# A change to a kernel

A Trainium2 kernel in raw Bass. Each change is traced through the code before it is run; then its result is given, and at the end why.

## The inputs

From the reference program:

~~~python
kernel_name = 'mk_sandwich_d2_jaxref_r8_cc8d99'
~~~

The reference program's inputs, by name, type and shape:

~~~text
L0_attn_hidden_states: float32 [2, 512, 512]
L0_attn_Wq: float32 [4096, 512]
L0_attn_Wk: float32 [1024, 512]
L0_attn_Wv: float32 [1024, 512]
L0_attn_Wo: float32 [512, 4096]
L0_ffn_lora_A: float32 [8, 16, 512]
L0_ffn_lora_B: float32 [8, 512, 16]
L0_ffn_W: float32 [512, 512]
L0_ffn_bias: float32 [512]
L0_ffn_lora_weights: float32 [8]
L1_attn_Wq: float32 [512, 4096]
L1_attn_bq: float32 [4096]
L1_attn_Wk: float32 [512, 4096]
L1_attn_bk: float32 [4096]
L1_attn_Wv: float32 [512, 4096]
L1_attn_bv: float32 [4096]
L1_attn_Wo: float32 [4096, 512]
L1_attn_bo: float32 [512]
L1_attn_gq: float32 [128]
L1_attn_gk: float32 [128]
L1_ffn_w1: float32 [1376, 512]
L1_ffn_w3: float32 [1376, 512]
L1_ffn_w2: float32 [512, 1376]
L1_ffn_lora_A1: float32 [16, 512]
L1_ffn_lora_B1: float32 [1376, 16]
L1_ffn_lora_A3: float32 [16, 512]
L1_ffn_lora_B3: float32 [1376, 16]
L1_ffn_lora_A2: float32 [16, 1376]
L1_ffn_lora_B2: float32 [512, 16]
~~~

## The kernel

This version passes the check below. Parts that the changes do not touch are left out, as marked.

~~~python
from contextlib import ExitStack
import concourse.bass as bass
from concourse import mybir
ALU = mybir.AluOpType
ACT = mybir.ActivationFunctionType
AXX = mybir.AxisListType.X
F32 = mybir.dt.float32
F32R = mybir.dt.float32r
P = 128
B, S, D = 2, 512, 512
T = B * S
TT = T // P
TB = S // P
C = D // P
HD = 128
NH = 32
GH = 4
NG = NH // GH
SLOTS = GH * B
TILES = SLOTS * TB
# ... lines 21 to 28 left out
TURN, EVAC, PV, OUT = 2, 3, 7, 8
TAIL = OUT + TILES
def steps_of(*items):
    by = {}
    for step, item in sorted(items, key=lambda x: x[0]):
        by.setdefault(step, []).append(item)
    return by
def in_order(by):
    return [x for step in sorted(by) for x in by[step]]
FIRST_BANK0 = [("k", 0), ("v", 0), ("vt", 0), ("q", 0)]
# ... lines 39 to 58 left out
QK = ("q", "k")
def any_use(x):
    return True
def of_qk(x):
# ... lines 63 to 65 left out
class Before:
    def __init__(self, first_bank, first_work):
        self.order, self.work_order = first_bank, first_work
    def done(self, x, kind=any_use):
        return sum(map(kind, self.order[:self.order.index(x) + 1]))
    def parity(self, x, kind=any_use):
        return (self.done(x, kind) - kind(x)) % 2
    def work_done(self, x):
        return self.work_order.index(x) + 1
class Body:
    def __init__(self, i, first, last, bank, bank_next, work, work_next, before):
        self.i, self.first, self.last = i, first, last
        self.bank_at = steps_of(*bank, *([] if last else bank_next))
        self.work_at = steps_of(*work, *([] if last else work_next))
        self.order = in_order(self.bank_at)
        self.work_order = in_order(self.work_at)
        self.whole = in_order(steps_of(*bank, *bank_next))
        self.n_work = len(work) + len(work_next)
        self.before = before
        self.next_work = {x for _, x in work_next}
        self.prev = before if first else Body(i - 1, True, False, bank, bank_next, work, work_next, before)
    def start(self, kind=any_use):
        return self.i * sum(map(kind, self.whole)) + sum(map(kind, self.before.order))
    def done(self, x, kind=any_use):
        return self.start(kind) + sum(map(kind, self.order[:self.order.index(x) + 1]))
    def parity(self, x, kind=any_use):
        return sum(map(kind, self.order[:self.order.index(x)])) % 2
# ... lines 93 to 96 left out
    def uses(self, n):
# ... lines 98 to 100 left out
    def lagged(self, n, of=TILES):
        return n < of and (n >= 0 or not self.first)
    def steps(self):
        return range(TAIL if self.last else TILES)
    def slot_at(self, n, lag):
        slot, t = divmod(n - lag, TB)
        return slot if t == 0 and self.lagged(slot, SLOTS) else None
def wait_past(engine, sem, m, per, count):
    if m.first and not (isinstance(count, int) and count > 0):
        return
    engine.wait_ge(sem, m.i * per + count)
class Split:
    def __init__(self, hi, lo):
        self.hi, self.lo = hi, lo
    def __getitem__(self, at):
        return Split(self.hi[at], self.lo[at])
    @property
    def passes(self):
        return self.hi, self.lo
def product(nc, out, left, right, first=True, last=True):
    nc.tensor.matmul(out, left.hi, right.lo, start=first, stop=False, skip_group_check=True)
    nc.tensor.matmul(out, left.lo, right.hi, start=False, stop=False, skip_group_check=True)
    return nc.tensor.matmul(out, left.hi, right.hi, start=False, stop=last, skip_group_check=True)
def rest(engine, out, full, hi):
    return engine.tensor_tensor(out, full, hi.bitcast(F32), ALU.subtract)
class Program:
    def __init__(self, nc, a):
        self.nc, self.a = nc, a
    def sb(self, ctx, name, shape, dt=F32):
        return ctx.enter_context(self.nc.sbuf_tensor(name, shape, dt))
    def split(self, ctx, name, shape):
        return Split(self.sb(ctx, name + "_hi", shape, F32R), self.sb(ctx, name + "_lo", shape, F32R))
# ... lines 133 to 136 left out
    def banks(self, ctx, name, n):
        return [ctx.enter_context(self.nc.psum_tensor(f"{name}{i}", [P, 512], F32)) for i in range(n)]
    def sem(self, ctx, name):
        return ctx.enter_context(self.nc.semaphore(name))
class RowNorms:
    def __init__(self, p, ctx, ctx0, name, rounds, half):
        self.half = half
        self.stats = p.sb(ctx, f"{name}_stats", [P, rounds, TT, 6])
        self.mean_var = p.sb(ctx, f"{name}_mean_var", [P, rounds, TT, 2])
        self.var = p.sb(ctx, f"{name}_var", [P, rounds, TT])
        self.rstd = p.sb(ctx, f"{name}_rstd", [P, rounds, TT])
        self.bias = p.sb(ctx, f"{name}_bias", [P, rounds, TT])
        sems = lambda what: [p.sem(ctx0, f"{name}_{what}{r}") for r in range(rounds)]
        self.measured, self.rooted, self.biased, self.normed = map(sems, "measured rooted biased normed".split())
    def sums(self, dve, r, t, rows):
        dve.bn_stats(self.stats[:, r, t], rows).then_inc(self.measured[r], 1)
    def spread(self, dve, *tiles):
        for r, t in tiles:
            dve.wait_ge(self.measured[r], 3 * t + 1)
            dve.bn_aggr(self.mean_var[:, r, t], self.stats[:, r, t]).then_inc(self.measured[r], 1)
        for r, t in tiles:
            dve.wait_ge(self.measured[r], 3 * t + 2)
            dve.tensor_scalar(self.var[:, r, t:t + 1], self.mean_var[:, r, t, 1:2], LN_EPS, None, ALU.add)\
                .then_inc(self.measured[r], 1)
    def root(self, pool, r, t):
        pool.wait_ge(self.measured[r], 3 * t + 3)
        pool.tensor_tensor(self.rstd[:, r, t:t + 1], self.var[:, r, t:t + 1], self.half[:, 0:1], ALU.pow)\
            .then_inc(self.rooted[r], 1)
    def center(self, dve, r, t):
        dve.wait_ge(self.rooted[r], t + 1)
        dve.scalar_tensor_tensor(self.bias[:, r, t:t + 1], self.mean_var[:, r, t, 0:1], -1.0,
                                 self.rstd[:, r, t:t + 1], ALU.mult, ALU.mult).then_inc(self.biased[r], 1)
    def scaled(self, act, r, t, out, rows):
# ... lines 170 to 175 stand in the diff
    L = f"l{layer}"
    tables = ((BANK0, BANK0_NEXT, WORK0, WORK0_NEXT, Before(FIRST_BANK0, FIRST_WORK0)) if causal
              else (BANK1, BANK1_NEXT, WORK1, WORK1_NEXT, Before(FIRST_BANK1, FIRST_WORK1)))
    before = tables[-1]
    HI = ("vt",) if causal else ("v", "tq", "tk")
    def of_hi(x):
        return x[0] in HI
    width = [(t + 1) * P if causal else S for t in range(TB)]
    with ExitStack() as ctx:
        sb = lambda n, s, dt=F32: p.sb(ctx, f"{L}_{n}", s, dt)
        split = lambda n, s: p.split(ctx, f"{L}_{n}", s)
        sem = lambda n: p.sem(ctx0, f"{L}_{n}")
        score = p.banks(ctx, f"{L}_score", 2)
        turned = p.banks(ctx, f"{L}_turned", 2)
        pv_bank, = p.banks(ctx, f"{L}_pv", 1)
        out_bank, = p.banks(ctx, f"{L}_out", 1)
        general = p.banks(ctx, f"{L}_general", 2)
        NPR = 4
        probs = sb("probs", [P, NPR, S])
        probsT = split("probsT", [P, TB, S])
        qT = split("qT", [P, 2, S])
        kT = split("kT", [P, 2, S])
        oT = split("oT", [P, S])
        w_out = split("w_out", [P, 2, D])
        stage = sb("stage", [P, 2, 512])
        negtop = sb("negtop", [P, TILES])
        total = sb("total", [P, TILES])
        inv = sb("inv", [P, TILES])
        s_score, s_negtop, s_exp, s_inv, s_norm, s_turn, s_turn_hi, s_turn_lo = map(
            sem, "score negtop exp inv norm turn turn_hi turn_lo".split())
        s_pv, s_o_hi, s_o_lo, s_out, s_added = map(sem, "pv o_hi o_lo out added".split())
        s_bank, s_bank_hi, s_free = map(sem, "bank bank_hi bank_free".split())
        s_stage = [sem("stage_even"), sem("stage_odd")]
        s_w_hi, s_w = sem("w_hi"), sem("w")
        s_const, s_zero = sem("const"), sem("zero")
        if causal:
            trig = sb("trig", [P, 4, S])
            mask_raw = sb("mask_raw", [P, P])
            mask = sb("mask", [P, P], F32R)
            ident_r = sb("ident_r", [P, P], F32R)
            s_mask = sem("mask")
            rope = sb("rope", [P, 2, 2, S])
            v_turn = sb("v_turn", [P, S])
            v = split("v", [P, B, TB * HD])
            w_q = split("w_q", [P, 2, C * HD])
            w_k = split("w_k", [P, C * HD])
            w_v = split("w_v", [P, C * HD])
            z = rope[:, 1]
            norms = RowNorms(p, ctx, ctx0, "first_norm", 1, half)
            s_x, s_x_turn, s_x_hi, s_x_lo = [sem("x_in0"), sem("x_in1")], sem("x_turn"), sem("x_hi"), sem("x_lo")
            s_rope_swap, s_rope_sin, s_rope_add, s_rope_hi, s_rope_lo = map(
                sem, "rope_swap rope_sin rope_add rope_hi rope_lo".split())
        else:
            y = sb("y", [P, B, 2, TB, GH * HD])
            v = split("v", [P, TB, GH * HD])
            w_q = split("w_q", [P, C, GH * HD])
            w_k = split("w_k", [P, C, GH * HD])
            w_v = split("w_v", [P, C, GH * HD])
# ... lines 234 to 240 left out
            s_sq, s_var, s_rrms, s_yn, s_gain = map(sem, "sq var rrms yn gain".split())
            s_bq, s_bk, s_bv, s_bo = map(sem, "bq bk bv bo".split())
        def w_dest(x):
            kind, j = x
            if kind == "wo":
                return w_out[:, j % 2]
            w = {"wq": w_q, "wk": w_k, "wv": w_v}[kind]
            if causal:
                return w[:, j % 2] if kind == "wq" else w[:, :]
            return w[:, j]
        def w_source(x, group):
            kind, j = x
            if kind == "wo" or (causal and kind == "wq"):
                return a[f"{L}_{kind}"][group * GH + j % GH]
            return a[f"{L}_{kind}"][group] if causal else a[f"{L}_{kind}"][group * C + j]
# ... lines 256 to 258 left out
        def loop(engine, body):
            body(Body(0, True, False, *tables))
            with engine.Fori(1, NG - 1) as i:
                body(Body(i, False, False, *tables))
            body(Body(NG - 1, False, True, *tables))
        block = ctx.enter_context(nc.Block())
        AHEAD, WEIGHTS_AT = 2, 6
        def columns(t):
            return slice(t * P, (t + 1) * P)
        def x_turned(t):
            return turned[t % 2][:].rearrange("p (c t) -> p c t", c=C)
        @block.sync
        def _(sp):
            if causal:
                for b in range(B):
                    rows = slice(b * TB, (b + 1) * TB)
                    sp.dma_start(acc[:, rows], x_rows[:, rows]).then_inc(s_x[b], 16)
            def load(k, group, x, free):
                if free is not None:
                    sp.wait_ge(s_w, free)
                sp.dma_start(stage[:, k % 2], w_source(x, group)).then_inc(s_stage[k % 2], 16)
            for k, x in enumerate(before.work_order):
                load(k, 0, x, k - 1 if k >= 2 else None)
                if k == 1 and causal:
                    sp.dma_start(trig[:], a["trig"]).then_inc(s_const, 16)
                    sp.dma_start(mask_raw[:], a["mask"]).then_inc(s_const, 16)
                if k == 1 and not causal:
                    sp.dma_start(b_qk[:, 0], a["l1_bq"][0:1].to_broadcast([P, GH * HD])).then_inc(s_bq, 16)
                    sp.dma_start(b_qk[:, 1], a["l1_bk"][0:1].to_broadcast([P, GH * HD])).then_inc(s_bk, 16)
                    sp.dma_start(gains[:, 0:1], a["l1_gq"]).then_inc(s_const, 16)
                    sp.dma_start(gains[:, 1:2], a["l1_gk"]).then_inc(s_const, 16)
                    sp.dma_start(b_v_all[:], a["l1_bv"]).then_inc(s_const, 16)
                    sp.dma_start(acc[:, 0], a["l1_bo"].to_broadcast([P, D])).then_inc(s_bo, 16)
            def body(m):
# ... lines 293 to 306 left out
        def _(pe):
            def bank_use(x, m, part=range(C)):
# ... lines 309 to 311 left out
                bank = general[m.parity(x)]
# ... lines 313 to 325 left out
                elif causal:
                    w = {"q": ("wq", x[1]), "k": ("wk", 0), "v": ("wv", 0)}[kind]
                    if 0 in part:
                        own = m is before or x not in (("q", 1), ("k", 1), ("v", 1))
                        pe.wait_ge(s_w, (m if own else m.prev).work_done(w))
                    batch = x[1] // GH if kind == "q" else x[1]
# ... lines 332 to 345 left out
            def halves(x, n):
                return causal and x[0] != "vt" and n > 0
# ... lines 348 to 458 left out
            def rope_swap(x, m):
                r, count = m.parity(x, of_qk), m.done(x, of_qk)
                act.wait_ge(s_bank, m.done(x))
                if m is not before:
                    act.wait_ge(s_rope_add, count - 2)
                bank, h = general[m.parity(x)], HD // 2
                act.activation(rope[0:h, r, 1], bank[h:HD, :], ACT.Copy)
                act.activation(rope[h:HD, r, 1], bank[0:h, :], ACT.Copy).then_inc(s_rope_swap, 1)
            def rope_hi(x, m):
                act.wait_ge(s_rope_add, m.done(x, of_qk))
                to = qT.hi[:, x[1] % 2] if x[0] == "q" else kT.hi[:, x[1]]
                act.activation(to, rope[:, m.parity(x, of_qk), 0], ACT.Copy).then_inc(s_rope_hi, 1)
# ... lines 471 to 507 left out
            def exponentials(m, n):
                t = n % TB
                act.wait_ge(s_negtop, m.i * TILES + n + 1)
                wait_past(act, s_turn, m, TILES, n - NPR + 1)
                act.activation(probs[:, n % NPR, 0:width[t]], score[n % 2][:, 0:width[t]], ACT.Exp,
                               bias=negtop[:, n:n + 1], accum_out=total[:, n:n + 1]).then_inc(s_exp, 1)
# ... lines 514 to 555 left out
        def _(dve):
            def bank_use(x, m):
# ... lines 558 to 562 left out
                if causal and kind in QK:
# ... lines 564 to 568 left out
                    last = dve.tensor_tensor(rope[:, r, 0], bank[:], trig[:, 2 * (kind == "q")], ALU.mult)
# ... lines 570 to 577 left out
                elif kind == "tk":
                    last = dve.scalar_tensor_tensor(kT.lo[:, x[1] % 2], bank[:], gains[:, 2:3],
                                                    kT.hi[:, x[1] % 2].bitcast(F32), ALU.mult, ALU.subtract)
                else:
# ... lines 582 to 584 left out
                    last = dve.tensor_tensor(y[:, x[1], r, x[2]], bank[:], b_qk[:, r], ALU.add)
# ... lines 586 to 632 left out
            def add_rows(m, j):
                slot, t = divmod(j % TILES, TB)
                row = slot // GH * TB + t
                wait_past(dve, s_out, m, TILES, j + 1)
                dve.tensor_tensor(acc[:, row], out_of(m, j)[:], acc[:, row], ALU.add).then_inc(s_added, 1)
# ... lines 638 to 674 left out
            def work(x, m, k):
                w0 = m.work_start() if m is not before else 0
                pool.wait_ge(s_w_hi, w0 + k + 1)
                rest(pool, w_dest(x).lo, stage[:, k % 2], w_dest(x).hi).then_inc(s_w, 1)
            def rope_add(x, m):
                r, count = m.parity(x, of_qk), m.done(x, of_qk)
                pool.wait_ge(s_rope_swap, count)
                pool.tensor_tensor(rope[:, r, 1], rope[:, r, 1], trig[:, 2 * (x[0] == "q") + 1], ALU.mult)\
                    .then_inc(s_rope_sin, 1)
                pool.wait_ge(s_rope_sin, count)
                pool.wait_ge(s_free, m.done(x))
                pool.tensor_tensor(rope[:, r, 0], rope[:, r, 0], rope[:, r, 1], ALU.add).then_inc(s_rope_add, 1)
            def rope_lo(x, m):
                r = m.parity(x, of_qk)
                pool.wait_ge(s_rope_hi, m.done(x, of_qk))
                hi, lo = (qT.hi[:, x[1] % 2], qT.lo[:, x[1] % 2]) if x[0] == "q" else (kT.hi[:, x[1]], kT.lo[:, x[1]])
                rest(pool, lo, rope[:, r, 0], hi).then_inc(s_rope_lo, 1)
# ... lines 692 to 744 left out
def linear_phase(p, ctx0, xT, acc, ident, half, x_rows, kept):
    nc, a = p.nc, p.a
    NR = 8 * RK
    ATTN, LIN_IN, LIN_OUT, NEXT_IN = range(4)
    AT = {"attn": 0, "add": 1, "lin_in": 2, "turn": 3, "rows": 4, "take": 5, "lin_out": 6, "add_out": 7,
          "next_in": 8, "turn_next": 9}
    WEIGHTS_AT = 2
    with ExitStack() as ctx:
        sb = lambda n, s, dt=F32: p.sb(ctx, f"lin_{n}", s, dt)
        split = lambda n, s: p.split(ctx, f"lin_{n}", s)
        sem = lambda n: p.sem(ctx0, f"lin_{n}")
        x = sb("x", [P, TT, D])
        z, z_next = sb("z", [P, 2, D]), sb("z_next", [P, 2, D])
        w_raw, a_raw, b_raw = sb("w_raw", [P, C, D]), sb("a_raw", [NR, D]), sb("b_raw", [NR, D])
        mix, bias, whole = sb("mix", [NR, 1]), sb("bias", [P, D]), sb("whole", [P, C, D])
        la, lb, w = split("la", [NR, D]), split("lb", [NR, D]), split("w", [P, C, D])
        merge, rows = p.banks(ctx, "lin_merge", 2), p.banks(ctx, "lin_rows", 2)
        turned, turned_next = p.banks(ctx, "lin_turned", 2), p.banks(ctx, "lin_turned_next", 2)
        norms = RowNorms(p, ctx, ctx0, "lin_norm", 4, half)
        s_x = [sem("x_in0"), sem("x_in1")]
        s_a, s_b, s_w, s_bias = sem("a_in"), sem("b_in"), sem("w_in"), sem("bias_in")
        s_scaled, s_hi, s_lo, s_merged, s_whole, s_w_hi, s_w_lo, s_rows, s_taken = map(
            sem, "scaled hi lo merged whole w_hi w_lo rows taken".split())
        s_add, s_add_out, s_turn, s_x_hi, s_x_lo, s_turn_next, s_next_hi, s_next_lo, s_kept = map(
            sem, "add add_out turn x_hi x_lo turn_next next_hi next_lo kept".split())
        block = ctx.enter_context(nc.Block())
# ... lines 771 to 775 left out
        steps = range(TT + AT["turn_next"])
# ... lines 777 to 853 left out
                for t in tiles_at(step, "add"):
# ... lines 855 to 893 left out
                for t in tiles_at(step, "rows"):
# ... lines 895 to 933 left out
def swiglu_phase(p, ctx0, xT, xT_words, acc, ident, half, kept, out_rows):
# ... lines 935 to 937 left out
    AT = {"attn": 0, "add": 1, "ffn_in": 2, "turn": 3}
# ... lines 939 to 942 left out
    with ExitStack() as ctx:
        sb = lambda n, s, dt=F32: p.sb(ctx, f"ffn_{n}", s, dt)
        split = lambda n, s: p.split(ctx, f"ffn_{n}", s)
        sem = lambda n: p.sem(ctx0, f"ffn_{n}")
# ... lines 947 to 958 left out
        rows = p.banks(ctx, "ffn_rows", TB)
        norms = RowNorms(p, ctx, ctx0, "ffn_norm", 3, half)
        s_x = [sem("x_in0"), sem("x_in1")]
        s_side = sem("side_in")
        s_tile = [sem("tile_even"), sem("tile_odd")]
        s_raw = [[sem(f"{w}_{k}") for k in ("even", "odd")] for w in ("w1", "w3", "w2")]
        s_tile_hi, s_tile_lo, s_merged, s_whole, s_w_hi, s_w_lo = map(
            sem, "tile_hi tile_lo merged whole w_hi w_lo".split())
        s_h1, s_h3, s_gate, s_gated, s_g_hi, s_g_lo, s_used, s_rows, s_taken = map(
            sem, "h1 h3 gate gated g_hi g_lo used rows taken".split())
        s_add, s_turn, s_x_hi, s_x_lo, s_kept, s_out_add, s_stored = map(
            sem, "add turn x_hi x_lo kept out_add stored".split())
        s_back = [sem("x_back0"), sem("x_back1")]
        block = ctx.enter_context(nc.Block())
        weights = w1, w3, w2
# ... lines 974 to 1149 left out
        def _(dve):
# ... lines 1151 to 1154 left out
            def whole(o):
                for j in range(3):
                    k = 3 * o + j
                    dve.wait_ge(s_raw[j][o % 2], 16 * (o // 2 + 1))
                    dve.wait_ge(s_merged, k + 1)
                    dve.tensor_tensor(raw(j, o), merge[k % 2][:], raw(j, o), ALU.add).then_inc(s_whole, 1)
            def norm_steps(steps):
                for step in steps:
                    if step == SIDE_AT:
                        dve.wait_ge(s_tile_hi, 1)
                        dve.scalar_tensor_tensor(side[32:64], side_raw[32:64], 2.0, side[32:64].bitcast(F32),
                                                 ALU.mult, ALU.subtract).then_inc(s_tile_lo, 1)
# ... lines 1167 to 1179 left out
                    for t in tiles_at(step, "turn"):
                        dve.wait_ge(s_x_hi, t + 1)
                        rest(dve, xT.lo[:, :, cols(t)], by_chunk(rows[t % TB]), xT.hi[:, :, cols(t)])\
                            .then_inc(s_x_lo, 1)
# ... lines 1184 to 1187 left out
            def add_out(t):
                dve.wait_ge(norms.normed[FFN_OUT], t + 1)
                x_t = x_back[t // TB][t % TB]
                dve.tensor_tensor(x_t, x_t, acc[:, t], ALU.add).then_inc(s_out_add, 1)
            norm_steps(FIRST)
            for b in range(B):
                for o in range(HT):
# ... lines 1195 to 1215 left out
                    dve.tensor_tensor(gated[b], h3[:], gate[b], ALU.mult).then_inc(s_gated, 1)
                    dve.wait_ge(s_g_hi, n + 1)
                    rest(dve, gT.lo[:, n % 2], gated[b], gT.hi[:, n % 2]).then_inc(s_g_lo, 1)
# ... lines 1219 to 1229 left out
        def _(pool):
            def whole_lo(o):
                for j in range(3):
                    pool.wait_ge(s_w_hi, 3 * o + j + 1)
                    rest(pool, weights[j].lo[:, o], raw(j, o), weights[j].hi[:, o]).then_inc(s_w_lo, 1)
            def norm_steps(steps):
                for step in steps:
                    if step == WHOLE_LO_AT:
                        whole_lo(0)
                    for t in tiles_at(step, "add"):
                        pool.wait_ge(s_x[t // TB], 16)
                        pool.wait_ge(norms.normed[ATTN], t + 1)
                        pool.tensor_tensor(x[:, t], x[:, t], acc[:, t], ALU.add).then_inc(s_add, 1)
                    for t in tiles_at(step, "attn"):
                        norms.root(pool, ATTN, t)
                    for t in tiles_at(step, "ffn_in"):
                        norms.root(pool, FFN_IN, t)
            norm_steps(FIRST)
            for o in range(HT):
                if o + 1 < HT:
                    whole_lo(o + 1)
                norm_steps(LATER.get(o, ()))
            for t in range(TT):
                norms.root(pool, FFN_OUT, t)
def build(nc, a, out):
    p = Program(nc, a)
    with ExitStack() as ctx:
        ident = p.sb(ctx, "ident", [P, P])
        half = p.sb(ctx, "half", [P, TB * GH])
        acc = p.sb(ctx, "acc", [P, TT, D])
        xT, xT_words = p.split_and_words(ctx, "xT", [P, C, T])
        made = p.sem(ctx, "made")
        x_rows = a["x"].rearrange("(t p) d -> p t d", p=P)
        out_rows = out.rearrange("(t p) d -> p t d", p=P)
        kept = nc.dram_tensor("x_kept", [T, D], F32, kind="Internal").ap().rearrange("(t p) d -> p t d", p=P)
        with nc.Block() as block:
            @block.gpsimd
            def _(pool):
                pool.memset(ident[:], 0.0).then_inc(made, 1)
                pool.wait_ge(made, 1)
                pool.affine_select(out=ident[:], in_=ident[:], compare_op=ALU.not_equal, fill=1.0, base=0,
# ... lines 1271 to 1277 stand in the diff
def layout(v):
    import numpy as np
    f = {k: np.asarray(x) for k, x in v.items()}
    tall = lambda w, n: w.T.reshape(C, P, n, HD).transpose(2, 1, 0, 3).reshape(n, P, C * HD)
    wide = lambda w: w.reshape(C, P, NG, GH * HD).transpose(2, 0, 1, 3).reshape(NG * C, P, GH * HD)
    inv_freq = (1.0 / np.float32(10000.0) ** (np.arange(0, HD, 2, dtype=np.float32) / np.float32(HD)))
    angle = np.arange(S, dtype=np.float32)[None, :] * inv_freq.astype(np.float32)[:, None]
    c, s = np.cos(angle), np.sin(angle)
    ahead = np.arange(P)[None, :] > np.arange(P)[:, None]
    out = {
        "x": f["L0_attn_hidden_states"].reshape(T, D),
        "l0_wq": tall(f["L0_attn_Wq"], NH), "l0_wk": tall(f["L0_attn_Wk"], NG), "l0_wv": tall(f["L0_attn_Wv"], NG),
        "l0_wo": f["L0_attn_Wo"].T.reshape(NH, HD, D),
        "trig": np.stack([x * k for k in (1.0, SCALE) for x in (np.concatenate([c, c]), np.concatenate([-s, s]))], 1),
        "mask": np.where(ahead, MASKED, 0.0),
        "l0_w": f["L0_ffn_W"].T, "l0_a": f["L0_ffn_lora_A"].reshape(8 * RK, D),
        "l0_b": f["L0_ffn_lora_B"].transpose(0, 2, 1).reshape(8 * RK, D), "l0_bias": f["L0_ffn_bias"].reshape(1, D),
        "l0_mix": f["L0_ffn_lora_weights"].reshape(8, 1),
        "l1_wq": wide(f["L1_attn_Wq"]), "l1_wk": wide(f["L1_attn_Wk"]), "l1_wv": wide(f["L1_attn_Wv"]),
        "l1_wo": f["L1_attn_Wo"].reshape(NH, HD, D),
        "l1_bq": f["L1_attn_bq"].reshape(NG, GH * HD), "l1_bk": f["L1_attn_bk"].reshape(NG, GH * HD),
        "l1_bv": f["L1_attn_bv"].reshape(NH, HD).T, "l1_bo": f["L1_attn_bo"].reshape(1, D),
        "l1_gq": f["L1_attn_gq"].reshape(HD, 1), "l1_gk": f["L1_attn_gk"].reshape(HD, 1),
    }
    def padded(w):
        return np.concatenate([w, np.zeros((w.shape[0], HP - HID), w.dtype)], axis=1)
    def thrice(w):
        three = np.zeros((3, 32, w.shape[1]), w.dtype)
        three[:, :RK] = w
        return three.reshape(96, w.shape[1])
# ... lines 1308 to 1326 left out
~~~

## The check

Each version is built for the chip and then run in the instruction-level simulator with its race detector on. The run must end, and the outputs must be finite and agree with the reference within bounds. A version can fail by a data race, a semaphore race, a deadlock, NaN or inf, wrong values, a read of memory that it has not written, or a refusal by the build. The simulator fills memory that was never written with NaN and refuses most reads of bytes that still belong to an earlier tile.

## Change 1, to the kernel above

~~~diff
--- before.py
+++ after.py
@@ -170,6 +170,485 @@
         act.wait_ge(self.biased[r], t + 1)
         act.activation(out, rows, ACT.Identity, bias=self.bias[:, r, t:t + 1], scale=self.rstd[:, r, t:t + 1])\
             .then_inc(self.normed[r], 1)
+GROUP_USES = {"q": SLOTS, "pv": SLOTS, "k": B, "v": B, "vt": B}
+class Uses:
+    def __init__(self, at, before):
+        self.at, self.before = at, before
+        self.whole = [x for n, x in sorted((n, x) for n, x in at if n < TILES)]
+        self.late = [x for n, x in at if x[1] < 0]
+class Weights:
+    def __init__(self, at, before):
+        self.at, self.before = at, before
+        self.whole = [x for n, x in sorted(at)]
+class Group:
+    def __init__(self, i, first, last, uses, weights, end):
+        self.i, self.first, self.last = i, first, last
+        self.table, self.weights, self.end = uses, weights, end
+        at = [(n, x) for n, x in uses.at if (x[1] >= 0 or not first) and
+              (n < TILES and x[1] < GROUP_USES[x[0]] if last else n < TILES)]
+        if last:
+            at += [(n + TILES, (x[0], x[1] + GROUP_USES[x[0]])) for n, x in uses.at if x[1] < 0]
+        self.order = [x for n, x in sorted(at)]
+        self.uses_at = steps_of(*at)
+        self.loads_at = steps_of(*[(n, x) for n, x in weights.at if not (last and x[2])])
+        self.loads = in_order(self.loads_at)
+    def start(self, kind=any_use):
+        skipped = 0 if self.first else sum(map(kind, self.table.late))
+        return self.i * sum(map(kind, self.table.whole)) + sum(map(kind, self.table.before)) - skipped
+    def own(self, x):
+        return x in self.order
+    def done(self, x, kind=any_use):
+        if x in self.order:
+            return self.start(kind) + sum(map(kind, self.order[:self.order.index(x) + 1]))
+        if self.first:
+            return sum(map(kind, self.table.before[:self.table.before.index(x) + 1]))
+        whole, earlier = self.table.whole, (x[0], x[1] + GROUP_USES[x[0]])
+        n = whole.index(earlier)
+        assert all(y in whole[:n] for y in self.table.late)
+        return self.start(kind) + sum(map(kind, whole[:n + 1])) - sum(map(kind, whole))
+    def parity(self, x, kind=any_use):
+        fixed = sum(map(kind, self.table.before)) - (0 if self.first else sum(map(kind, self.table.late)))
+        return (fixed + sum(map(kind, self.order[:self.order.index(x)]))) % 2
+    def load_start(self):
+        return self.i * len(self.weights.whole) + len(self.weights.before)
+    def loaded(self, kind, head):
+        if (kind, head, 0) in self.weights.whole:
+            return self.load_start() + self.weights.whole.index((kind, head, 0)) + 1
+        if self.first:
+            return self.weights.before.index((kind, head, 0)) + 1
+        return self.load_start() - len(self.weights.whole) + self.weights.whole.index((kind, head, 1)) + 1
+    def loaded_next(self, kind, head):
+        return self.load_start() + self.weights.whole.index((kind, head, 1)) + 1
+    def lagged(self, n, of=TILES):
+        return n < of and (n >= 0 or not self.first)
+    def steps(self):
+        return range(self.end if self.last else TILES)
+    def slot_at(self, n, lag):
+        slot, t = divmod(n - lag, TB)
+        return slot if t == 0 and self.lagged(slot, SLOTS) else None
+class FirstUses:
+    first = True
+    def __init__(self, order):
+        self.order = order
+    def done(self, x, kind=any_use):
+        return sum(map(kind, self.order[:self.order.index(x) + 1]))
+    def parity(self, x, kind=any_use):
+        return (self.done(x, kind) - kind(x)) % 2
+NORM_LAG, BLOCK_LAG, MOVE_LAG, LAND_LAG, PV_LAG, OUT_LAG = 1, 2, 5, 9, 11, 12
+END0 = TILES + OUT_LAG
+PER_MOVE = TB * TB * 16
+USES0 = ([(4 * s - 4, ("q", s)) for s in range(1, SLOTS + 1)]
+         + [(n, (kind, b)) for b, at in ((1, (6, 9, 14)), (2, (18, 21, 26))) for kind, n in zip(("k", "v", "vt"), at)]
+         + [((4 * s + PV_LAG) % TILES, ("pv", s - SLOTS * (4 * s + PV_LAG >= TILES))) for s in range(SLOTS)])
+LOADS0 = ([(4 * h + 1, ("wo", h, 0)) for h in range(GH)] + [(7, ("wk", 0, 1)), (11, ("wv", 0, 1))]
+          + [(4 * h + 15, ("wq", h, 1)) for h in range(GH)])
+FIRST_LOADS0 = [("wk", 0, 0), ("wv", 0, 0)] + [("wq", h, 0) for h in range(GH)]
+def of_turned(x):
+    return x[0] in ("vt", "pv")
+def grouped_attention(p, ctx0, xT, acc, ident, half, x_rows):
+    nc, a = p.nc, p.a
+    before = FirstUses(FIRST_BANK0)
+    uses, weights = Uses(USES0, FIRST_BANK0), Weights(LOADS0, FIRST_LOADS0)
+    width = [(t + 1) * P for t in range(TB)]
+    with ExitStack() as ctx:
+        sb = lambda n, s, dt=F32: p.sb(ctx, f"l0_{n}", s, dt)
+        split = lambda n, s: p.split(ctx, f"l0_{n}", s)
+        sem = lambda n: p.sem(ctx0, f"l0_{n}")
+        score = p.banks(ctx, "l0_score", 2)
+        out_bank = p.banks(ctx, "l0_out", TB)
+        general = p.banks(ctx, "l0_general", 2)
+        NPR = 4
+        probs = sb("probs", [P, NPR, S])
+        blocks = sb("blocks", [P, 2, TB, TB, P])
+        with ExitStack() as early:
+            moved = p.sb(early, "l0_moved", [P, 2, TB, TB, P])
+        probsT_lo = sb("probsT_lo", [P, 2, TB, TB, P], F32R)
+        probsT_hi = sb("probsT_hi", [P, TB, TB, P], F32R)
+        qT = split("qT", [P, 2, S])
+        kT = split("kT", [P, B, S])
+        oT = split("oT", [P, 2, S])
+        w_out = split("w_out", [P, GH, D])
+        w_q = split("w_q", [P, GH, C * HD])
+        w_k = split("w_k", [P, C * HD])
+        w_v = split("w_v", [P, C * HD])
+        v = split("v", [P, B, TB * HD])
+        v_turn = sb("v_turn", [P, S])
+        w_raw = sb("w_raw", [P, 2, 512])
+        trig = sb("trig", [P, 4, S])
+        mask = sb("mask", [P, S])
+        rope = sb("rope", [P, 2, 2, S])
+        negtop = sb("negtop", [P, TILES])
+        total = sb("total", [P, TILES])
+        inv = sb("inv", [P, TILES])
+        z = rope[:, 1]
+        x_turn = out_bank[0:2]
+        norms = RowNorms(p, ctx, ctx0, "first_norm", 1, half)
+        s_score, s_negtop, s_exp, s_inv, s_norm, s_block = map(sem, "score negtop exp inv norm block".split())
+        s_move = [sem("move_even"), sem("move_odd")]
+        s_land_hi, s_land_lo = sem("land_hi"), sem("land_lo")
+        s_bank, s_bank_hi, s_free, s_out, s_added = map(sem, "bank bank_hi bank_free out added".split())
+        s_raw = [sem("raw_even"), sem("raw_odd")]
+        s_w_hi, s_w = sem("w_hi"), sem("w")
+        s_const, s_zero, s_clear = sem("const"), sem("zero"), sem("clear")
+        s_x, s_x_turn, s_x_hi, s_x_lo = [sem("x_in0"), sem("x_in1")], sem("x_turn"), sem("x_hi"), sem("x_lo")
+        s_rope_swap, s_rope_sin, s_rope_add, s_rope_hi, s_rope_lo = map(
+            sem, "rope_swap rope_sin rope_add rope_hi rope_lo".split())
+        W = {"wq": w_q, "wo": w_out}
+        def w_dest(x):
+            kind, h, _ = x
+            return W[kind][:, h] if kind in W else {"wk": w_k, "wv": w_v}[kind][:, :]
+        def w_source(x, group):
+            kind, h, _ = x
+            return a[f"l0_{kind}"][group * GH + h] if kind in W else a[f"l0_{kind}"][group]
+        def loop(engine, body):
+            body(Group(0, True, False, uses, weights, END0))
+            with engine.Fori(1, NG - 1) as i:
+                body(Group(i, False, False, uses, weights, END0))
+            body(Group(NG - 1, False, True, uses, weights, END0))
+        def columns(t):
+            return slice(t * P, (t + 1) * P)
+        def x_turned(t):
+            return x_turn[t % 2][:].rearrange("p (c t) -> p c t", c=C)
+        def by_quarter(rows):
+            return rows.rearrange("p (g x) -> p g x", g=TB)
+        def by_token(bank):
+            return bank[:].rearrange("p (g t i) -> p t g i", g=TB, t=TB)
+        def tokens(rows):
+            return rows.rearrange("p (t g i) -> p t g i", g=TB, t=TB)
+        def landing_chunks(n, m):
+            for lag, chunks in ((LAND_LAG, (0, 1)), (LAND_LAG + 1, (2, 3))):
+                slot = m.slot_at(n, lag)
+                if slot is not None:
+                    for k in chunks:
+                        yield slot, k
+        AHEAD, WEIGHTS_AT = 2, 6
+        block = ctx.enter_context(nc.Block())
+        @block.sync
+        def _(sp):
+            for b in range(B):
+                rows = slice(b * TB, (b + 1) * TB)
+                sp.dma_start(acc[:, rows], x_rows[:, rows]).then_inc(s_x[b], 16)
+            def load(k, group, x, free):
+                if free is not None:
+                    sp.wait_ge(s_w, free)
+                sp.dma_start(w_raw[:, k % 2], w_source(x, group)).then_inc(s_raw[k % 2], 16)
+            for k, x in enumerate(weights.before):
+                load(k, 0, x, k - 1 if k >= 2 else None)
+                if k == 1:
+                    sp.dma_start(trig[:], a["trig"]).then_inc(s_const, 16)
+                    sp.dma_start(mask[:, S - P:S], a["mask"]).then_inc(s_const, 16)
+            def move(m, slot):
+                wait_past(sp, s_block, m, TILES, TB * (slot + 1))
+                sp.nop(nofuse=True)
+                if not (m.first and slot < 2):
+                    sp.wait_ge(s_bank, m.done(("pv", slot - 2)))
+                else:
+                    sp.wait_ge(s_clear, 1)
+                for g in range(TB):
+                    for c in range(TB):
+                        sp.dma_start(moved[32 * c:32 * c + 32, slot % 2, :, g],
+                                     blocks[32 * g:32 * g + 32, slot % 2, :, c]).then_inc(s_move[slot % 2], 16)
+            def body(m):
+                for n in m.steps():
+                    for x in m.loads_at.get(n, []):
+                        k = m.loads.index(x)
+                        load(k, m.i + x[2], x, m.load_start() + k - 1)
+                    slot = m.slot_at(n, MOVE_LAG)
+                    if slot is not None:
+                        move(m, slot)
+            loop(sp, body)
+        @block.tensor
+        def _(pe):
+            def bank_use(x, m, part=range(C)):
+                kind, j = x
+                if 0 in part and (m is not before or m.done(x) > 2):
+                    pe.wait_ge(s_free, m.done(x) - 2)
+                bank = general[m.parity(x)]
+                if kind == "pv":
+                    wait_past(pe, s_land_lo, m, TILES, TB * (j + 1))
+                    b, h = divmod(j % SLOTS, GH)
+                    if h == 0:
+                        pe.wait_ge(s_free, m.done(("vt", b)))
+                    for k in range(TB):
+                        seen = slice(k * 32, P)
+                        right = Split(probsT_hi[:, k, :, seen], probsT_lo[:, j % 2, k, :, seen])
+                        last = product(nc, by_quarter(bank[:])[:, :, seen], v[:, b, k * HD:(k + 1) * HD], right,
+                                       k == 0, k == TB - 1)
+                elif kind == "vt":
+                    pe.wait_ge(s_free, m.done(("v", j)))
+                    for t in range(TB):
+                        last = pe.transpose(bank[:, t * P:(t + 1) * P], v_turn[:, t * P:(t + 1) * P], ident[:])
+                else:
+                    batch, h = divmod(j % SLOTS, GH) if kind == "q" else (j % B, 0)
+                    ahead = m is not before and j >= GROUP_USES[kind]
+                    if 0 in part:
+                        if m is before:
+                            pe.wait_ge(s_w, weights.before.index((f"w{kind}", h, 0)) + 1)
+                        else:
+                            pe.wait_ge(s_w, (m.loaded_next if ahead else m.loaded)(f"w{kind}", h))
+                    left = w_dest((f"w{kind}", h, 0))
+                    for c in part:
+                        last = product(nc, bank[:], left[:, c * HD:(c + 1) * HD],
+                                       xT[:, c, batch * S:(batch + 1) * S], c == 0, c == C - 1)
+                if C - 1 in part:
+                    last.then_inc(s_bank, 1)
+            def halves(x, n):
+                return x[0] in ("q", "k", "v") and n > 0
+            for t in range(TT):
+                pe.wait_ge(norms.normed[0], t + 1)
+                if t >= 2:
+                    pe.wait_ge(s_x_lo, t - 1)
+                for c in range(C):
+                    last = pe.transpose(x_turn[t % 2][:, c * P:(c + 1) * P], z[:, t % 2, c * P:(c + 1) * P], ident[:])
+                last.then_inc(s_x_turn, 1)
+            pe.wait_ge(s_x_lo, TT)
+            for x in before.order:
+                bank_use(x, before)
+            def project(m, slot, t):
+                b, h = divmod(slot, GH)
+                if t == 0:
+                    pe.wait_ge(s_free, m.done(("pv", slot)))
+                    if b >= 0:
+                        pe.wait_ge(s_w, m.loaded("wo", h))
+                if h == 0:
+                    wait_past(pe, s_added, m, B * TB, TB * (b - 1) + t + 1)
+                last = product(nc, out_bank[t][:], oT[:, slot % 2, t * P:(t + 1) * P], w_out[:, h], h == 0, h == GH - 1)
+                last.then_inc(s_out, 1)
+            def body(m):
+                for n in m.steps():
+                    if n < TILES:
+                        slot, t = divmod(n, TB)
+                        if t == 0:
+                            pe.wait_ge(s_rope_lo, m.done(("q", slot), of_qk))
+                        wait_past(pe, s_exp, m, TILES, n - 1)
+                        last = product(nc, score[n % 2][:, 0:width[t]], qT[:, slot % 2, t * P:(t + 1) * P],
+                                       kT[:, slot // GH, 0:width[t]])
+                        last.then_inc(s_score, 1)
+                    if m.lagged(n - OUT_LAG):
+                        project(m, *divmod(n - OUT_LAG, TB))
+                    for x in m.uses_at.get(n, []):
+                        bank_use(x, m, range(C // 2, C) if halves(x, n) else range(C))
+                    for x in m.uses_at.get(n + 1, []):
+                        if n + 1 < TILES and halves(x, n + 1):
+                            bank_use(x, m, range(C // 2))
+            loop(pe, body)
+        @block.scalar
+        def _(act):
+            def work(x, m, k):
+                if m is before:
+                    start = 0
+                else:
+                    start = m.load_start()
+                    kind, h, _ = x
+                    if kind == "wo":
+                        wait_past(act, s_out, m, TILES, TB * (h + GH + 1 - SLOTS))
+                    else:
+                        act.wait_ge(s_bank, m.done(("q", GH + h) if kind == "wq" else (kind[1], 1)))
+                act.wait_ge(s_raw[k % 2], 8 * (start + k - k % 2) + 16)
+                act.activation(w_dest(x).hi, w_raw[:, k % 2], ACT.Copy).then_inc(s_w_hi, 1)
+            def bank_hi(x, m):
+                kind, j = x
+                bank = general[m.parity(x)]
+                act.wait_ge(s_bank, m.done(x))
+                if kind == "vt":
+                    act.activation(v.hi[:, j % B], bank[:], ACT.Copy).then_inc(s_bank_hi, 1)
+                else:
+                    wait_past(act, s_out, m, TILES, TB * (j - 1))
+                    act.activation(tokens(oT.hi[:, j % 2]), by_token(bank), ACT.Copy).then_inc(s_bank_hi, 1)
+            def rope_swap(x, m):
+                r, count = m.parity(x, of_qk), m.done(x, of_qk)
+                act.wait_ge(s_bank, m.done(x))
+                if m is not before:
+                    act.wait_ge(s_rope_add, count - 2)
+                bank, h = general[m.parity(x)], HD // 2
+                act.activation(rope[0:h, r, 1], bank[h:HD, :], ACT.Copy)
+                act.activation(rope[h:HD, r, 1], bank[0:h, :], ACT.Copy).then_inc(s_rope_swap, 1)
+            def rope_hi(x, m):
+                act.wait_ge(s_rope_add, m.done(x, of_qk))
+                to = qT.hi[:, x[1] % 2] if x[0] == "q" else kT.hi[:, x[1] % B]
+                act.activation(to, rope[:, m.parity(x, of_qk), 0], ACT.Copy).then_inc(s_rope_hi, 1)
+            for t in range(TT + 1):
+                if t == WEIGHTS_AT:
+                    for k in range(AHEAD):
+                        work(weights.before[k], before, k)
+                if t < TT:
+                    if t >= 2:
+                        act.wait_ge(s_x_turn, t - 1)
+                    norms.scaled(act, 0, t, z[:, t % 2], acc[:, t])
+                if t >= 1:
+                    act.wait_ge(s_x_turn, t)
+                    act.activation(xT.hi[:, :, columns(t - 1)], x_turned(t - 1), ACT.Copy).then_inc(s_x_hi, 1)
+            for k in range(AHEAD, len(weights.before)):
+                work(weights.before[k], before, k)
+            for x in before.order:
+                if x[0] == "vt":
+                    bank_hi(x, before)
+                elif x[0] in QK:
+                    rope_swap(x, before)
+                    rope_hi(x, before)
+            def exponentials(m, n):
+                t = n % TB
+                act.wait_ge(s_negtop, m.i * TILES + n + 1)
+                wait_past(act, s_block, m, TILES, n - NPR + 1)
+                act.activation(probs[:, n % NPR, 0:width[t]], score[n % 2][:, 0:width[t]], ACT.Exp,
+                               bias=negtop[:, n:n + 1], scale=-1.0, accum_out=total[:, n:n + 1]).then_inc(s_exp, 1)
+            def landed_hi(m, slot, k):
+                if k == 0:
+                    wait_past(act, s_move[slot % 2], m, SLOTS // 2 * PER_MOVE, (slot // 2 + 1) * PER_MOVE)
+                seen = slice(k * 32, P)
+                act.activation(probsT_hi[:, k, :, seen], moved[:, slot % 2, k, :, seen], ACT.Copy)\
+                    .then_inc(s_land_hi, 1)
+            def body(m):
+                for n in m.steps():
+                    if n < TILES:
+                        exponentials(m, n)
+                    for slot, k in landing_chunks(n, m):
+                        landed_hi(m, slot, k)
+                    for x in m.uses_at.get(n - 1, []):
+                        if x[0] in QK:
+                            rope_hi(x, m)
+                    for x in m.loads_at.get(n, []):
+                        work(x, m, m.loads.index(x))
+                    for x in m.uses_at.get(n, []):
+                        if of_turned(x):
+                            bank_hi(x, m)
+                        elif x[0] in QK:
+                            rope_swap(x, m)
+            loop(act, body)
+        @block.vector
+        def _(dve):
+            def bank_use(x, m):
+                kind, j = x
+                bank = general[m.parity(x)]
+                if of_turned(x):
+                    dve.wait_ge(s_bank_hi, m.done(x, of_turned))
+                else:
+                    dve.wait_ge(s_bank, m.done(x))
+                if kind in QK:
+                    r = m.parity(x, of_qk)
+                    count = m.done(x, of_qk)
+                    if m is not before:
+                        dve.wait_ge(s_rope_lo, count - 2)
+                    dve.wait_ge(s_rope_swap, count)
+                    last = dve.tensor_tensor(rope[:, r, 0], bank[:], trig[:, 2 * (kind == "q")], ALU.mult)
+                elif kind == "v":
+                    last = dve.tensor_copy(v_turn[:], bank[:])
+                elif kind == "vt":
+                    last = rest(dve, v.lo[:, j % B], bank[:], v.hi[:, j % B])
+                else:
+                    last = rest(dve, tokens(oT.lo[:, j % 2]), by_token(bank), tokens(oT.hi[:, j % 2]))
+                last.then_inc(s_free, 1)
+            for t in range(TT + 2):
+                if t < TT:
+                    dve.wait_ge(s_x[t // TB], 16)
+                    norms.sums(dve, 0, t, acc[:, t])
+                    norms.spread(dve, (0, t))
+                    norms.center(dve, 0, t)
+                if t >= 2:
+                    dve.wait_ge(s_x_hi, t - 1)
+                    rest(dve, xT.lo[:, :, columns(t - 2)], x_turned(t - 2), xT.hi[:, :, columns(t - 2)])\
+                        .then_inc(s_x_lo, 1)
+            dve.wait_ge(s_const, 32)
+            for x in before.order:
+                bank_use(x, before)
+            dve.memset(mask[:, 0:S - P], 0.0).then_inc(s_zero, 1)
+            for t in range(TT):
+                last = dve.memset(acc[:, t], 0.0)
+            last.then_inc(s_zero, 1)
+            dve.wait_ge(s_zero, 2)
+            def tops(m, n):
+                w = width[n % TB]
+                dve.wait_ge(s_score, m.i * TILES + n + 1)
+                dve.nop(nofuse=True)
+                dve.tensor_tensor_reduce(out=score[n % 2][:, 0:w], in0=score[n % 2][:, 0:w], in1=mask[:, S - w:S],
+                                         scale=-1.0, scalar=3.0e38, op0=ALU.add, op1=ALU.min,
+                                         accum_out=negtop[:, n:n + 1]).then_inc(s_negtop, 1)
+            def turn_blocks(m, n):
+                slot, t = divmod(n, TB)
+                wait_past(dve, s_norm, m, TILES, n + 1)
+                if t == 0:
+                    wait_past(dve, s_move[slot % 2], m, SLOTS // 2 * PER_MOVE, slot // 2 * PER_MOVE)
+                if m.first and n == 0:
+                    dve.wait_ge(s_clear, 1)
+                w = width[t]
+                to = blocks[:, slot % 2].rearrange("p k c x -> p (k c) x")[:, 0:w // 32, 32 * t:32 * t + 32]
+                dve.transpose(to, probs[:, n % NPR, 0:w]).then_inc(s_block, 1)
+            def landed_lo(m, slot, k):
+                wait_past(dve, s_land_hi, m, TILES, TB * slot + k + 1)
+                seen = slice(k * 32, P)
+                rest(dve, probsT_lo[:, slot % 2, k, :, seen], moved[:, slot % 2, k, :, seen], probsT_hi[:, k, :, seen])\
+                    .then_inc(s_land_lo, 1)
+            def add_rows(m, b, t):
+                wait_past(dve, s_out, m, TILES, TB * (b * GH + GH - 1) + t + 1)
+                row = b % B * TB + t
+                dve.tensor_tensor(acc[:, row], out_bank[t][:], acc[:, row], ALU.add).then_inc(s_added, 1)
+            def body(m):
+                for n in m.steps():
+                    if m.lagged(n - NORM_LAG):
+                        j = (n - NORM_LAG) % TILES
+                        wait_past(dve, s_exp, m, TILES, n - NORM_LAG + 1)
+                        dve.reciprocal(inv[:, j:j + 1], total[:, j:j + 1]).then_inc(s_inv, 1)
+                    if n < TILES:
+                        tops(m, n)
+                    for slot, k in landing_chunks(n, m):
+                        landed_lo(m, slot, k)
+                    if m.lagged(n - BLOCK_LAG):
+                        turn_blocks(m, n - BLOCK_LAG)
+                    slot, t = divmod(n - OUT_LAG, TB)
+                    if m.lagged(n - OUT_LAG) and slot % GH == GH - 1:
+                        add_rows(m, slot // GH, t)
+                    for x in m.uses_at.get(n, []):
+                        bank_use(x, m)
+            loop(dve, body)
+        @block.gpsimd
+        def _(pool):
+            def work(x, m, k):
+                w0 = m.load_start() if m is not before else 0
+                pool.wait_ge(s_w_hi, w0 + k + 1)
+                rest(pool, w_dest(x).lo, w_raw[:, k % 2], w_dest(x).hi).then_inc(s_w, 1)
+            def rope_add(x, m):
+                r, count = m.parity(x, of_qk), m.done(x, of_qk)
+                pool.wait_ge(s_rope_swap, count)
+                pool.tensor_tensor(rope[:, r, 1], rope[:, r, 1], trig[:, 2 * (x[0] == "q") + 1], ALU.mult)\
+                    .then_inc(s_rope_sin, 1)
+                pool.wait_ge(s_rope_sin, count)
+                pool.wait_ge(s_free, m.done(x))
+                pool.tensor_tensor(rope[:, r, 0], rope[:, r, 0], rope[:, r, 1], ALU.add).then_inc(s_rope_add, 1)
+            def rope_lo(x, m):
+                r = m.parity(x, of_qk)
+                pool.wait_ge(s_rope_hi, m.done(x, of_qk))
+                hi, lo = (s.__getitem__((slice(None), x[1] % 2)) for s in
+                          ((qT.hi, qT.lo) if x[0] == "q" else (kT.hi, kT.lo)))
+                rest(pool, lo, rope[:, r, 0], hi).then_inc(s_rope_lo, 1)
+            pool.memset(blocks[:], 0.0).then_inc(s_clear, 1)
+            for t in range(TT):
+                if t == WEIGHTS_AT:
+                    for k in range(AHEAD):
+                        work(weights.before[k], before, k)
+                norms.root(pool, 0, t)
+            for k in range(AHEAD, len(weights.before)):
+                work(weights.before[k], before, k)
+            for x in before.order:
+                if x[0] in QK:
+                    rope_add(x, before)
+                    rope_lo(x, before)
+            def body(m):
+                for n in m.steps():
+                    if m.lagged(n - NORM_LAG):
+                        j = (n - NORM_LAG) % TILES
+                        tile = probs[:, j % NPR, 0:width[j % TB]]
+                        wait_past(pool, s_inv, m, TILES, n - NORM_LAG + 1)
+                        pool.nop(nofuse=True)
+                        pool.tensor_scalar(tile, tile, inv[:, j:j + 1], 1.0, ALU.mult, ALU.mult).then_inc(s_norm, 1)
+                    for x in m.uses_at.get(n - 2, []):
+                        if x[0] in QK:
+                            rope_lo(x, m)
+                    for x in m.loads_at.get(n, []):
+                        work(x, m, m.loads.index(x))
+                    for x in m.uses_at.get(n, []):
+                        if x[0] in QK:
+                            rope_add(x, m)
+            loop(pool, body)
 def attention_phase(p, ctx0, layer, xT, acc, ident, half, x_rows=None):
     nc, a = p.nc, p.a
     causal = layer == 0
@@ -1271,7 +1750,7 @@
                                    pattern=[[-1, P]], channel_multiplier=1).then_inc(made, 1)
                 pool.memset(half[:], -0.5).then_inc(made, 1)
                 pool.wait_ge(made, 3)
-        attention_phase(p, ctx, 0, xT, acc, ident, half, x_rows)
+        grouped_attention(p, ctx, xT, acc, ident, half, x_rows)
         linear_phase(p, ctx, xT, acc, ident, half, x_rows, kept)
         attention_phase(p, ctx, 1, xT, acc, ident, half)
         swiglu_phase(p, ctx, xT, xT_words, acc, ident, half, kept, out_rows)
~~~

### Trace

1. The diff by hunk.
   - New `Uses`, `Weights`, `Group`, `FirstUses`: they count bank uses and weight loads, and yield wait values and parities.
   - New `USES0`, `LOADS0`, `FIRST_LOADS0` and the lags: step numbers for general-bank uses and for loads.
   - New `grouped_attention`: buffers `probs`, `blocks`, `moved`, `probsT_lo/hi`, `qT`, `kT`, `oT`, `w_*`, `v`, `w_raw`, `trig`, `mask`, `rope`; PSUM 2 score + 4 out + 2 general; new semaphores; programs for sync, tensor, scalar, vector, gpsimd.
   - `build`: layer 0 calls `grouped_attention`.

2. Space. Per partition: `ident` 0.5, `acc` 16 and `xT` 32 KiB. Inside the phase: `probs` 8, `blocks` 16, `probsT_lo` 16, `probsT_hi` 8, `qT`, `kT`, `oT` 24, `w_out` and `w_q` 32, `w_k` and `w_v` 8, `v` 8, `v_turn` 2, `w_raw` 4, `trig` 8, `mask` 2, `rope` 8. That is about 144 + 48.5 KiB, plus small tables, well below the 208 KiB that the Trainium skill's SBUF page calls usable. PSUM is exactly 8 banks.

3. Does `moved` collide with something? It is opened in `early`, which closes before `probsT_lo` is allocated with the same shape and size, so the two share bytes. `landed_lo` then reads `moved[:, slot % 2, k, :, seen]` and writes `probsT_lo` at the same elements, in place. `landed_hi` has read them earlier, and `wait_past(dve, s_land_hi, ...)` orders that. The next DMA into this half waits on `s_bank` for `("pv", slot - 2)`, after PE's read. This closes.

4. `probsT_hi` has a single buffer. `landed_hi` for slot s runs at step 4s+9, and PE reads slot s-1 at step 4s+7. At 4s+7 scalar runs `bank_hi(("pv", s-1))`, whose `act.wait_ge(s_bank, m.done(x))` precedes the overwrite. Closed.

5. The block transpose. Tile t, partition block g, key block 4k+c lands in `blocks[32g+a, slot, k, c, 32t+b]`. The DMA puts it at `moved[32c+a, slot, k, g, 32t+b]`, so the partition is key 32c+a of key tile k and the column is token 128t+32g+b. `seen = slice(k*32, P)` keeps t ≥ k. The first product with k=0 starts the whole bank, and later ones add on a subset. `by_token` restores the token order. Bytes never transposed are zero from `pool.memset(blocks[:], 0.0)`, waited for through `s_clear`. Sixteen DMAs of 16 give 256 = `PER_MOVE`.

6. `moved` semaphores. Both slots of one parity share `s_move[parity]`, but `move(slot)` is issued only after pv of slot-2, which needed the full earlier count. The counts per group are 4 × 256 = `SLOTS // 2 * PER_MOVE`. Closed.

7. Bank counts. `whole` of the uses has 8 q + 6 k/v/vt + 8 pv = 22 entries; of qk 10, of turned 10, all even, so parities survive the Fori. Group 1 starts at 22+4-2 = 24; group 0 has 4 before plus 20 of its own = 24. For `("pv", -3)` in group i, `done` maps to `("pv", 5)`, with both late uses (steps 3 and 7) ahead of it. For the last group, `self.order` itself is filtered and `done` indexes it. These agree.

8. Masking. `tops` takes min of -(score + mask) and writes the negated row back; `exponentials` uses `scale=-1.0` with bias `negtop`, giving exp(s - max). Mask columns 0..383 are zeroed before `s_zero` reaches 2, and the raw block is waited for by `s_const` 32. Closed.

9. Weight loads, middle group. Sorted, `weights.whole` is wo0 (1), wo1 (5), wk (7), wo2 (9), wv (11), wo3 (13), wq0 (15), wq1 (19), wq2 (23), wq3 (27): ten entries. `load_start()` is 10i + 6. In group 1 it is 16; `loaded("wo", 3)` is 16 + 5 + 1 = 22, and wo3 is the sixth `work` there, so `s_w` becomes 22. The wait at step 24 (slot 3, t=0) is met. `w_raw` parity holds because 6 and 10 are even.

10. Weight loads, last group. `self.loads_at = steps_of(*[(n, x) for n, x in weights.at if not (last and x[2])])` drops wk, wv and the four wq, whose third field is 1. Left are wo0, wo1, wo2, wo3, four loads with k = 0..3. Does `loaded` count these? It returns `self.load_start() + self.weights.whole.index((kind, head, 0)) + 1`, and `weights.whole` is the unfiltered list of ten. So with `load_start()` = 7·10 + 6 = 76:
    - wo0: wait 77, reached by the first load.
    - wo1: wait 78, reached by the second.
    - wo2: wait 76+3+1 = 80, while wo2 itself gives 79; 80 comes with wo3.
    - wo3: wait 76+5+1 = 82, while the last group's fourth and final load gives 80.

11. Can anything else raise `s_w` to 82? Its only increment is in gpsimd `work`: six before the loop, ten in each of groups 0 to 6, four in group 7, which is 6+70+4 = 80. No increment follows. In `project`, slot 3, t=0 gives b=0, h=3, so `if b >= 0: pe.wait_ge(s_w, m.loaded("wo", h))` is executed at step 24 of the last group. PE waits for 82 for ever.

12. Is that point reached without an earlier stop? Load k waits `s_w` ≥ 76+k-1, which four consecutive loads satisfy; scalar waits `s_raw` at 8·76+16 = 624 = 39·16 for k=0, right for the 39th load of that parity. wo h is overwritten after `s_out` has passed slot h-4. The kT rewrite at step 19 follows scores through 15, and v[0] at 26 follows pv 3 at 23. `out_bank` reuse waits for `s_added`. Cross-engine waits at one step point at work already issued in that step or earlier, so groups 0 to 6 proceed.

13. Weighing. The aliasing, the single `probsT_hi` and the DMA counts close. The fault in steps 10 and 11 is certain on every schedule: the last group's wait counts loads that this group omits. The forecast is a hang of PE at slot 3's projection in the last group, with the other engines stopping behind it.

Verdict before the run: it deadlocks (chance of passing: 3 in 100).

### Result

The version deadlocked.

~~~text
DeadlockException: Deadlock detected!
simulate(): machine quiescent with 42 timeline(s) still parked — deadlock:
  core 0 I-2397: parked on SemWait { wait: SyncWait { sync_type: semaphore, id: 123, ant_name: Some("l0_w"), wait_mode: sem_ge_imm, wait_value: Some(82), wait_reg: None }, receive_overhead_ns: 29 }
  core 0 I-2416: parked on DeviceAcqu
~~~

## Trying a fix

Steps 10 and 11 of the trace already found this fault. In the message, I-2397 is parked on `l0_w`, the semaphore `s_w`, at wait_value 82: the count asked for wo3 in the last group, where only 80 is reached. The second parked entry is cut short.

~~~diff
--- before.py
+++ after.py
@@ -214,5 +214,5 @@
     def loaded(self, kind, head):
         if (kind, head, 0) in self.weights.whole:
-            return self.load_start() + self.weights.whole.index((kind, head, 0)) + 1
+            return self.load_start() + self.loads.index((kind, head, 0)) + 1
         if self.first:
             return self.weights.before.index((kind, head, 0)) + 1
~~~

`self.loads` equals `weights.whole` in groups 0 to 6, so their waits stay. In group 7 the four wo waits become 77, 78, 79 and 80, each raised by its own load. The branch for third field 1 counts a full earlier group and stays right, and `loaded_next` is not called in the last group. No space changes. What could remain is a race in the last group's tail or after it, or wrong values from any group, which the hang would have hidden. Chance of passing: 86 in 100.

The patched version passed the check.

The run confirms that the new count ends the hang and that no second fault lay behind it in the check; the patched version was not run on a chip. The patch cures the fault: the last group now waits for the loads it issues. It gives up no overlap and no part of the change. The wait in `project` could have taken the corrected count instead.

## Why change 1 failed

The rule comes from the code: a wait's count must follow the list that is actually issued. In the last group that list is `self.loads`. Head 2 had the same slip, but wo3's increment still supplied its count.

Before the change, layer 0 ran through `Body`, whose `work_order` leaves out `work_next` when `last` is set. Its waits likely took their index from that list; the lines that would show it are left out.

On a chip (not run) the wait would be just as unsatisfiable; the Trainium skill's page on debugging hangs lists this as a cause.

The trace in hindsight. The forecast was right, and steps 10 and 11 decided it. One slip: step 6 says "Both slots of one parity", but a group has four slots of each parity, as its own 4 × 256 shows. Step 12's "Cross-engine waits at one step point at work already issued" was asserted without being listed. The result settles that doubt up to this wait, since only the last group can ask for so high a count: group 6 ends at 76. The patched version passed, which settles it for the rest of the last group.

To carry over. When a last loop trip drops some loads, recompute each wait value for a load issued in that trip from the filtered list, and compare the largest wait with the total number of increments.
